# A change to a kernel

A Trainium2 kernel in raw Bass. Each change is traced through the code before it is run; then its result is given, and at the end why.

## The inputs

The reference program's inputs, by name, type and shape:

~~~text
x: float32 [4, 512, 256]
ctx_1024: float32 [4, 64, 256]
L0_attn_lambdas: float32 [6, 1, 1, 256]
L0_attn_k_A: float32 [256, 64]
L0_attn_k_B: float32 [64, 256]
L0_attn_g_A: float32 [256, 128]
L0_attn_g_B: float32 [128, 256]
L0_attn_w_A: float32 [256, 64]
L0_attn_w_B: float32 [64, 256]
L0_attn_w_miu: float32 [1, 1, 256]
L0_attn_a_A: float32 [256, 64]
L0_attn_a_B: float32 [64, 256]
L0_attn_a_time: float32 [1, 1, 256]
L0_attn_x_A: float32 [256, 192]
L0_attn_x_B: float32 [6, 32, 256]
L0_attn_x_miu: float32 [1, 1, 256]
L0_attn_x_time: float32 [4, 64]
L0_attn_gn_gamma: float32 [256]
L0_attn_gn_beta: float32 [256]
L0_attn_rW: float32 [256, 256]
L0_attn_kW: float32 [256, 256]
L0_attn_vW: float32 [256, 256]
L0_attn_oW: float32 [256, 256]
L0_xattn_Wq: float32 [16, 256, 16]
L0_xattn_bq: float32 [16, 16]
L0_xattn_Wk: float32 [16, 256, 16]
L0_xattn_bk: float32 [16, 16]
L0_xattn_Wv: float32 [16, 256, 16]
L0_xattn_bv: float32 [16, 16]
L0_xattn_Wo: float32 [256, 256]
L0_xattn_bo: float32 [256]
L0_ffn_Wg: float32 [256, 8]
L0_ffn_bg: float32 [8]
L0_ffn_W1: float32 [8, 256, 1024]
L0_ffn_W2: float32 [8, 256, 1024]
L0_ffn_W3: float32 [8, 1024, 256]
L1_attn_in_proj_w: float32 [4, 256, 1024]
L1_attn_conv_w: float32 [4, 512, 4]
L1_attn_conv_b: float32 [4, 512]
L1_attn_x_proj_w: float32 [4, 512, 48]
L1_attn_dt_proj_w: float32 [4, 16, 512]
L1_attn_dt_proj_b: float32 [4, 512]
L1_attn_A_log: float32 [4, 512, 16]
L1_attn_D: float32 [4, 512]
L1_attn_out_proj_w: float32 [4, 512, 256]
L1_attn_ln_w: float32 [4, 256]
L1_attn_ln_b: float32 [4, 256]
L1_xattn_fm_w: float32 [16, 16]
L1_xattn_fm_b: float32 [16]
L1_xattn_fc_w: float32 [256, 512]
L1_xattn_fc_b: float32 [256]
L1_ffn_ln1_g: float32 [256]
L1_ffn_ln1_b: float32 [256]
L1_ffn_w1: float32 [1024, 256]
L1_ffn_b1: float32 [1024]
L1_ffn_ln2_g: float32 [1024]
L1_ffn_ln2_b: float32 [1024]
L1_ffn_w2: float32 [256, 1024]
L1_ffn_b2: float32 [256]
~~~

## The kernel

This version passes the check below. Parts that the changes do not touch are left out, as marked.

~~~python
from contextlib import ExitStack
import numpy as np
import concourse.bass as bass
from concourse import mybir
F32 = mybir.dt.float32
BF16 = mybir.dt.bfloat16
U32 = mybir.dt.uint32
I32 = mybir.dt.int32
ALU = mybir.AluOpType
ACT = mybir.ActivationFunctionType
AX = mybir.AxisListType
ds, ts = bass.ds, bass.ts
P = 128
B, T, D = 4, 512, 256
TOK = B * T
NT = TOK // P
TPB = T // P
DC = D // P
LN_EPS = 1e-5
class Steps:
    def __init__(self, sem, names, before=0):
        self.sem, self.names, self.next, self.before = sem, names.split(), 0, before
# ... lines 23 to 27 left out
    def at(self, name, turn=0):
        return self.sem, (turn + self.before) * len(self.names) + self.names.index(name) + 2
    def done(self, turn=0):
# ... lines 31 to 34 left out
    def sb(name, shape, dt=F32):
        return ctx.enter_context(nc.sbuf_tensor(name, shape, dt))
    def pb(name, shape, dt=F32):
        return ctx.enter_context(nc.psum_tensor(name, shape, dt))
    def sem(name):
        return ctx.enter_context(nc.semaphore(name))
# ... lines 41 to 44 left out
def begin(eng, *steps):
    for s in steps:
        eng.sem_inc(s.sem, 1 + s.before * len(s.names))
def full(t):
    return t[tuple(slice(None) for _ in t.shape)]
# ... lines 50 to 52 left out
    sb, pb, sem = memory(nc, ctx)
    m = Shared()
    m.x = sb("x", [P, NT, D])
    m.ident = sb("ident", [P, P])
# ... lines 57 to 72 left out
    sb, pb, sem = memory(nc, ctx)
# ... lines 74 to 82 left out
    at = np.arange(width)
# ... lines 84 to 133 left out
LN_VECTOR, LN_SCALAR = "lnstats lnmean lneps lnrstd lnout", "lnsqrt"
class ln_buffers:
    def __init__(self, sb, name, n):
        self.n = n
        self.stats, self.mv = sb(f"{name}_stats", [P, n, 6]), sb(f"{name}_mv", [P, n, 2])
        self.sd, self.rstd = sb(f"{name}_sd", [P, n]), sb(f"{name}_rstd", [P, n])
def ln_vector(nc, v, m, dve, act, turn, ln, src, dst, eps=LN_EPS, pre="ln"):
    ln_statistics(nc, v, m, dve, turn, ln, src, eps, pre)
    ln_normalise(nc, v, dve, act, turn, ln, src, dst, pre)
def ln_statistics(nc, v, m, dve, turn, ln, src, eps=LN_EPS, pre="ln"):
# ... lines 144 to 153 left out
def ln_normalise(nc, v, dve, act, turn, ln, src, dst, pre="ln"):
# ... lines 155 to 160 left out
def ln_scalar(nc, a, dve, act, turn, ln, pre="ln"):
    a.wait_ge(*dve.at(pre + "eps", turn))
    nc.scalar.activation(ln.sd[:, :], ln.sd[:, :], ACT.Sqrt).then_inc(*act(pre + "sqrt"))
# ... lines 164 to 176 left out
def rwkv_features(nc, g, m):
    with ExitStack() as ctx:
        sb, pb, sem = memory(nc, ctx)
# ... lines 180 to 189 left out
        xs = sb("rf_xs", [P, TPB, D])
        xT = sb("rf_xT", [P, DC, T + 1])
# ... lines 192 to 203 left out
        bank = [pb(f"rf_p{i}", [P, 512]) for i in range(8)]
        weights_in, x_staged = sem("rf_weights_in"), sem("rf_x_staged")
        zeroed = sem("rf_zeroed")
        signal = lambda name, steps: Steps(sem(f"rf_{name}"), steps, 2)
# ... lines 208 to 274 left out
                    nc.vector.scalar_tensor_tensor(wide(yw), wide(yw), 0.0, wide(e1), ALU.max, ALU.add).then_inc(*dve_t("sp"))
# ... lines 276 to 487 left out
def rwkv_scan(nc, g, m):
# ... lines 489 to 492 left out
    with ExitStack() as ctx:
        sb, pb, sem = memory(nc, ctx)
# ... lines 495 to 515 left out
        bank = [pb(f"rs_p{i}", [P, 512]) for i in range(8)]
# ... lines 517 to 520 left out
        signal = lambda name, steps: Steps(sem(f"rs_{name}"), steps, 1)
        each = lambda name: " ".join(f"{name}{h}" for h in heads) + " "
# ... lines 523 to 527 left out
        dvf, acf = signal("vector_f", "cum dif left right base end"), signal("scalar_f", "ep em")
        pes, dvs, acs = signal("tensor_s", "s0 s1 s2 s3 y"), signal("vector_s", "s0 s1 s2 s3 carry"), signal("scalar_s", "y")
# ... lines 530 to 541 left out
        with nc.Block() as block:
# ... lines 543 to 705 left out
            def _(t):
# ... lines 707 to 735 left out
                def body(it, state=True):
# ... lines 737 to 775 left out
                    for q in range(NCH):
                        s = slice(CH * q, CH * q + CH)
                        for h in heads:
                            hp, po = half[h]
                            hc = slice(h * N1, (h + 1) * N1)
# ... lines 781 to 801 left out
        sb, pb, sem = memory(nc, ctx)
# ... lines 803 to 805 left out
        gn, ln = ln_buffers(sb, "ro_gn", NG), ln_buffers(sb, "ro_ln", TPB)
# ... lines 807 to 809 left out
        bank = [pb(f"ro_p{i}", [P, 512]) for i in range(4)]
        weights_in = sem("ro_weights_in")
        signal = lambda name, steps: Steps(sem(f"ro_{name}"), steps, 1)
# ... lines 813 to 896 left out
HC = H2 // DC
def cross_attention(nc, g, m):
    UN = TPB * DC
    NPAIR = HC // 2
    NE = 4
    LAG = 3
    with ExitStack() as ctx:
        sb, pb, sem = memory(nc, ctx)
# ... lines 905 to 912 left out
        xs = sb("ca_xs", [P, TPB, D])
        xT, qT = sb("ca_xT", [P, DC, T]), sb("ca_qT", [P, DC, T])
# ... lines 915 to 918 left out
        mx, sm = sb("ca_mx", [P, NE, HC]), sb("ca_sm", [P, NE, HC])
        E, A = sb("ca_E", [P, NE, HC, SK]), sb("ca_A", [P, NE, HC, SK])
        aT = sb("ca_aT", [P, DC, NPAIR, T])
        oT = sb("ca_oT", [P, DC, T])
        ln = ln_buffers(sb, "ca_ln", TPB)
        bank = [pb(f"ca_p{i}", [P, 512]) for i in range(8)]
        context_in, weights_in = sem("ca_context_in"), sem("ca_weights_in")
        us = range(UN)
        signal = lambda name, steps: Steps(sem(f"ca_{name}"), steps, 1)
# ... lines 928 to 952 left out
                    nc.gpsimd.tensor_copy(xs[:, :, :], m.x[:, ds(TPB * b, TPB), :]).then_inc(*pool_h("xs"))
# ... lines 954 to 984 left out
                    def at(u):
                        a.wait_ge(*pe_u.at(f"at{u}", b))
                        tl, c = u // DC, u % DC
                        nc.scalar.activation(aT[:, c, :, tl * P:(tl + 1) * P], bank[6 + u % 2][:, :].rearrange("p (j n) -> p j n", j=NPAIR), ACT.Copy).then_inc(*act_u(f"at{u}"))
# ... lines 989 to 1089 left out
                    def at(u):
                        t.wait_ge(*pool_u.at(f"nm{u}", b))
                        if u == 0:
                            t.wait_ge(*dve_t.at("res", b - 1))
                        if u >= 2:
                            t.wait_ge(*act_u.at(f"at{u - 2}", b))
                        for j in range(NPAIR):
                            i = nc.tensor.transpose(bank[6 + u % 2][:, j * P:(j + 1) * P], A[:, u % NE, 2 * j:2 * j + 2, :].rearrange("p h s -> p (h s)"), m.ident[:, :])
                        i.then_inc(*pe_u(f"at{u}"))
# ... lines 1099 to 1137 left out
def expert_memory(nc, ctx, m):
    sb, pb, sem = memory(nc, ctx)
    m.rows_in = nc.dram_tensor("expert_rows", [SLOTS, D], F32, kind="Internal").ap()
    m.rows_out = nc.dram_tensor("expert_results", [SLOTS + 1, D], F32, kind="Internal").ap()
# ... lines 1142 to 1145 left out
    m.w_in = [sem(f"me_w_in{e}") for e in range(NE5)]
# ... lines 1147 to 1149 left out
def moe_route(nc, g, m):
    with ExitStack() as ctx:
        sb, pb, sem = memory(nc, ctx)
# ... lines 1153 to 1155 left out
        first = sb("mr_first", [P, E8, NT])
        expert = sb("mr_expert", [P, NT, E8])
        xs, xT = sb("mr_xs", [P, TPB, D]), sb("mr_xT", [P, DC, T])
# ... lines 1159 to 1163 left out
        before, seq = sb("mr_before", [P, E8, NT]), sb("mr_seq", [P, NT, E8])
        tot = sb("mr_tot", [P, E8, NT])
        pick = sb("mr_pick", [P, 2, NT, E8])
        pos, over, slot = sb("mr_pos", [P, 2, NT]), sb("mr_over", [P, 2, NT]), sb("mr_slot", [P, 2, NT])
        bank = [pb(f"mr_p{i}", [P, 512]) for i in range(4)]
# ... lines 1169 to 1174 left out
        act2 = Steps(sem("mr_scalar2"), "exp")
        dve2 = Steps(sem("mr_vector2"), "top topi topf hot label tot scan before seq pick pos over cap slot1 slot2 slot "
                     "idx diff one w1 w2")
        with nc.Block() as block:
# ... lines 1179 to 1194 left out
                    nc.gpsimd.tensor_copy(xs[:, :, :], m.x[:, ds(TPB * b, TPB), :]).then_inc(*pool("xs"))
# ... lines 1196 to 1225 left out
            def _(v):
# ... lines 1227 to 1229 left out
                tt, tsc = nc.vector.tensor_tensor, nc.vector.tensor_scalar
# ... lines 1231 to 1268 left out
                nc.vector.tensor_reduce(full(pos), full(pick), AX.X, ALU.add).then_inc(*dve2("pos"))
# ... lines 1270 to 1288 left out
def moe_experts(nc, g, m):
    NE, FC = NE5, FC5
    disp, outs, W12, W3, w_in = m.rows_in, m.rows_out, m.W12, m.W3, m.w_in
    TURNS = E8 // NE
    with ExitStack() as ctx:
        sb, pb, sem = memory(nc, ctx)
# ... lines 1295 to 1300 left out
        ln = ln_buffers(sb, "me_ln", TPB)
        bank = [pb(f"me_p{i}", [P, 512]) for i in range(8)]
# ... lines 1303 to 1309 left out
        dve2 = Steps(sem("me_vector2"), "y1 y2 " + LN_VECTOR)
        act2 = Steps(sem("me_scalar2"), LN_SCALAR)
        idx = lambda k, i: bass.IndirectOffsetOnAxis(ap=m.slot[:, k, i:i + 1], axis=0)
        with nc.Block() as block:
# ... lines 1314 to 1327 left out
            def _(po):
# ... lines 1329 to 1334 left out
                for e in es:
                    po.wait_ge(o_out[e], 32 * TURNS + 32)
# ... lines 1337 to 1340 left out
            def _(a):
# ... lines 1342 to 1344 left out
                with a.Fori(0, TURNS) as i:
                    for e in es:
# ... lines 1347 to 1362 left out
                        nc.scalar.activation(oe[e][0:CT[2][1], 2, :], bank[7][0:CT[2][1], 0:D], ACT.Copy).then_inc(*act(f"o{e}"))
# ... lines 1364 to 1370 left out
            def _(v):
# ... lines 1372 to 1379 left out
                v.wait_ge(*dve.turns(TURNS))
# ... lines 1381 to 1392 left out
            def _(t):
                begin(t, pe)
                with t.Fori(0, TURNS) as i:
                    for e in es:
# ... lines 1397 to 1402 left out
                        for c in range(DC):
                            for q, (s0, n) in enumerate(CT):
                                s = nc.tensor.transpose(bank[c][:, s0:s0 + n], xe[e][0:n, q, c * P:(c + 1) * P], m.ident[0:n, 0:n])
                        s.then_inc(*pe(f"xT{e}"))
                        t.wait_ge(w_in[e], 48 * i + 48)
# ... lines 1408 to 1422 left out
        sb, pb, sem = memory(nc, ctx)
# ... lines 1424 to 1429 left out
NL6, DI, DSTATE, DCONV, DTR = 4, 512, 16, 4, 16
MC = DI // P
SPLIT = 8
SU, CU = DSTATE // SPLIT, 2
NBUF, NBC = 4, 3
def mamba(nc, g, m):
    TURNS = NL6 * B
    UN = SPLIT * MC // CU
    us = range(UN)
    assert MC == B
    with ExitStack() as ctx:
        sb, pb, sem = memory(nc, ctx)
        scratch = nc.dram_tensor("mamba_BC", [TURNS, 2 * DSTATE, T], F32, kind="Internal").ap()
        stash = nc.dram_tensor("mamba_x", [P, NT, D], F32, kind="Internal").ap()
        in_w, out_w = sb("mb_in_w", [P, DC, 2 * DI]), sb("mb_out_w", [P, MC, D])
        xp_w, dt_w = sb("mb_xp_w", [P, MC, DTR + 2 * DSTATE]), sb("mb_dt_w", [DTR, DI])
        convd, diagD = sb("mb_convd", [P, MC * DCONV, P]), sb("mb_diagD", [P, MC, P])
        colv = sb("mb_columns", [P, NL6 * MC, 2])
# ... lines 1448 to 1454 stand in the diff
        yg0, yg1 = sb("mb_yg0", [P, 2, CU, T]), sb("mb_yg1", [P, CU, T])
        poly, lnv = sb("mb_poly", [P, MC, T]), sb("mb_lnv", [P, MC, T])
        z = upad[:, :, DCONV - 1:]
        pr = sb("mb_pr", [DTR + 2 * DSTATE, T])
# ... lines 1459 to 1473 stand in the diff
        per = lambda *names: " ".join(f"{n}{k}{c}" for k in us for c in "ab" for n in names)
# ... lines 1475 to 1486 stand in the diff
        def sz(turn, c):
            return sz1[:, turn % 2, c - CU, :] if c >= CU else sz0[:, c, :]
        def yg(turn, c):
            return yg1[:, c - CU, :] if c >= CU else yg0[:, turn % 2, c, :]
        def buffer(k, it):
            return BC[(UN * it + k) % NBC]
        def layer(turn):
            return turn // B
        def tiles(turn, i=0, n=TPB):
            at = TPB * (turn % B) + i
            return m.x[:, at:at + n, :]
        def row(turn, i):
            return m.x[:, TPB * (turn % B) + i, :]
        def colj(j, c, k):
            return colv[:, MC * layer(j) + c, k:k + 1]
        with nc.Block() as block:
            @block.sync
            def _(sp):
                def input_weights(l):
                    sp.dma_start(full(in_w), g["L1_attn_in_proj_w"][l].rearrange("(c p) n -> p c n", p=P)).then_inc(iw_in, 16)
                    sp.dma_start(full(convd), g["mamba_taps"][l]).then_inc(cw_in, 16)
                def skips(l):
                    sp.dma_start(full(diagD), g["mamba_skips"][l]).then_inc(dd_in, 16)
                def feature_weights(l):
                    sp.dma_start(full(xp_w), g["L1_attn_x_proj_w"][l].rearrange("(c p) n -> p c n", p=P)).then_inc(w_in, 16)
                    sp.dma_start(full(dt_w), g["L1_attn_dt_proj_w"][l]).then_inc(w_in, 16)
                def tail_weights(l):
                    sp.dma_start(full(out_w), g["L1_attn_out_proj_w"][l].rearrange("(c p) n -> p c n", p=P)).then_inc(ow_in, 16)
                def affine_weights(l):
                    sp.dma_start(full(lnw), g["L1_attn_ln_w"][l:l + 1, :].rearrange("o n -> (o n)").partition_broadcast(P)).then_inc(lw_in, 16)
                    sp.dma_start(full(lnb), g["L1_attn_ln_b"][l:l + 1, :].rearrange("o n -> (o n)").partition_broadcast(P)).then_inc(lw_in, 16)
                def load_bc(k, it):
                    e = k % HALF
                    src = scratch[it:it + 1, :, :].rearrange("o (x n) t -> (o x) n t", x=2)[:, SU * e:SU * (e + 1), :].partition_broadcast(P)
                    sp.dma_start(full(buffer(k, it)), src).then_inc(bc_in[(UN * it + k) % NBC], 16)
                def store_bc(j):
                    sp.wait_ge(*acf.at("pr", j))
                    sp.dma_start(scratch[j:j + 1, :, :].rearrange("o n t -> (o n) t"), pr[DTR:, :]).then_inc(bc_out, 16)
                for dst, src in ((full(A), g["L1_attn_A_log"].rearrange("l (c p) n -> p (l c) n", p=P)),
                                 (full(colv), g["mamba_columns"])):
                    sp.dma_start(dst, src).then_inc(all_in, 16)
# ... lines 1528 to 1530 left out
                sp.dma_start(stash, full(m.x)).then_inc(stashed, 16)
                store_bc(0)
                sp.wait_ge(bc_out, 16)
                for k in range(NBC):
                    load_bc(k, 0)
                for it in range(TURNS):
                    j, l = it + 1, layer(it)
                    more, ending = j < TURNS, l + 1 < NL6
                    for k in range(NBC, UN):
                        kb, tb = before(k, it, NBC)
                        sp.wait_ge(*pos.at(f"hc{kb}b", tb))
# ... lines 1542 to 1545 left out
                        if k == 8 and it % B == 1:
                            sp.wait_ge(*pot.at("lb", B * l - 1))
# ... lines 1548 to 1550 left out
                        if k == 11 and it % B == 2 and ending:
                            sp.wait_ge(*ppf.at("d3", j))
                            feature_weights(l + 1)
                        if k == 13 and it % B == 2 and ending:
                            sp.wait_ge(*ppf.at("z3", j))
                            input_weights(l + 1)
                        if k == 13 and it % B == 3 and ending:
                            sp.wait_ge(*pps.at("D1", it))
                            skips(l + 1)
                    if more:
                        sp.wait_ge(bc_out, 16 * j + 16)
                        for k in range(NBC):
# ... lines 1563 to 1572 stand in the diff
            @block.gpsimd
# ... lines 1574 to 1580 stand in the diff
                def large_part(j):
# ... lines 1582 to 1588 stand in the diff
                    po.wait_ge(*pof.at("pl", j))
                    tt(delta[:, j % 2, :, :], full(lnv), full(poly), ALU.add).then_inc(*pof("dl"))
                def rate_input(j):
                    po.wait_ge(*pof.at("dl", j))
                    tt(full(poly), delta[:, j % 2, :, :], u[:, j % 2, :, :], ALU.mult).then_inc(*pof("du"))
                def affine(turn):
                    spread = lambda r: r[:, :].rearrange("p (o n) -> p o n", o=1).broadcast_to([P, TPB, D])
                    po.wait_ge(*dvt.at("lnrstd", turn))
                    for i in range(TPB):
                        s = nc.gpsimd.tensor_scalar(row(turn, i), row(turn, i), ln.mv[:, i, 0:1], ln.rstd[:, i:i + 1], ALU.subtract, ALU.mult)
                    s.then_inc(*pot("ln"))
                    po.wait_ge(lw_in, 32 * layer(turn) + 32)
                    po.wait_ge(*pot.at("ln", turn))
# ... lines 1602 to 1611 stand in the diff
                        for c, part in enumerate("ab"):
                            po.wait_ge(*dvs.at(f"sc{k}{part}", it))
                            hk = h[k % NBUF][:, c, :, :]
                            tt(hk, hk, buffer(k, it)[:, 1, :, :], ALU.mult).then_inc(*pos(f"hc{k}{part}"))
                        if it + 1 < TURNS and k == 10:
                            large_part(it + 1)
                        if it + 1 < TURNS and k == 11:
                            small_part(it + 1)
                        if it + 1 < TURNS and k == 12:
                            rate_sum(it + 1)
                        if it + 1 < TURNS and k == 13:
                            rate_input(it + 1)
# ... lines 1624 to 1638 stand in the diff
                        i = av(xT[:, c, :], bank[c][:, :], ACT.Copy)
                    i.then_inc(*acf("xT"))
                def copy_u(j, c):
                    if c == 0:
                        a.wait_ge(*pof.at("pl", j - 1))
                    a.wait_ge(*ppf.at(f"u{c}", j))
                    av(upad[:, c, DCONV - 1:], bank[c % 2][:, :], ACT.Copy).then_inc(*acf(f"u{c}"))
                def silu_u(j, c):
                    if c == 0:
                        a.wait_ge(*pps.at("D1", j - 2))
                        a.wait_ge(*pof.at("du", j - 2))
                    a.wait_ge(*ppf.at(f"v{c}", j))
                    av(u[:, j % 2, c, :], bank[c % 2][:, :], ACT.Silu, bias=colj(j, c, CB)).then_inc(*acf(f"v{c}"))
                def silu_z(j, c):
                    a.wait_ge(*(dvg.at("gate1", j - 2) if c >= CU else dvg.at("gate0", j - 1)))
                    a.wait_ge(*ppf.at(f"z{c}", j))
                    av(sz(j, c), bank[c % 2][:, :], ACT.Silu).then_inc(*acf(f"z{c}"))
                def copy_pr(j):
                    a.wait_ge(*ppf.at("pr", j))
                    a.wait_ge(bc_out, 16 * j)
                    av(pr[:, :], bank[0][0:DTR + 2 * DSTATE, :], ACT.Copy).then_inc(*acf("pr"))
                def softplus1(j, cs):
                    if cs[0] == 0:
                        a.wait_ge(*acs.at(f"dA{UN - 1}b", j - 2))
                        a.wait_ge(*pof.at("du", j - 2))
                    for c in cs:
                        a.wait_ge(*ppf.at(f"d{c}", j))
                        av(z[:, c, :], bank[1 - c % 2][:, :], ACT.Abs, bias=colj(j, c, DTB))
                        av(delta[:, j % 2, c, :], bank[1 - c % 2][:, :], ACT.Relu, bias=colj(j, c, DTB)).then_inc(*acf(f"d{c}"))
                def softplus2(j):
                    a.wait_ge(*acf.at("d3", j))
                    av(z, z, ACT.Exp, scale=-1.0).then_inc(*acf("ze"))
                    a.wait_ge(*acf.at("ze", j))
                    a.wait_ge(*pof.at("dl", j - 1))
                    av(full(lnv), z, ACT.Ln, bias=1.0).then_inc(*acf("ln"))
                    a.wait_ge(*acf.at("ln", j))
                    av(full(lnv), full(lnv), ACT.Relu, bias=shift[:, 0:1]).then_inc(*acf("mx"))
# ... lines 1676 to 1684 stand in the diff
                    for c, part in enumerate("ab"):
                        a.wait_ge(*dvs.at(f"bx{kb}{part}", tb))
                        av(du[c][:, :], poly[:, half * CU + c, :], ACT.Copy).then_inc(*acd(f"du{half}{part}"))
                def residual(turn):
                    a.wait_ge(*ppt.at("out", turn))
                    a.wait_ge(stashed, 16)
                    for half in range(2):
                        i = av(tiles(turn, 2 * half, 2), bank[half][:, :].rearrange("p (t n) -> p t n", t=2), ACT.Copy)
                    i.then_inc(*act_("res"))
# ... lines 1694 to 1716 stand in the diff
                    for k in us:
                        e, half = k % HALF, k // HALF
                        if k == 0:
                            a.wait_ge(*pof.at("dl", it))
                        kb, tb = before(k, it, 2)
                        for c, part in enumerate("ab"):
                            a.wait_ge(*dvs.at(f"sc{kb}{part}", tb))
                            for s in range(SU):
                                mc, n = half * CU + c, e * SU + s
                                i = av(dA[k % 2][:, c, s, 1:], delta[:, it % 2, mc, 1:], ACT.Exp, scale=A[:, MC * layer(it) + mc, n:n + 1])
                            i.then_inc(*acs(f"dA{k}{part}"))
# ... lines 1728 to 1737 left out
                        if more and k == 7:
                            copy_pr(j)
                        if more and k == 8:
                            softplus1(j, (0, 1))
                        if more and k == 9:
                            softplus1(j, (2, 3))
                            softplus2(j)
                        if more and k in (11, 12):
                            silu_z(j, 2 * k - 22)
# ... lines 1747 to 1762 stand in the diff
                flat = lambda t: t.rearrange("p s t -> p (s t)")
                begin(v, dvf, dvs, dvg, dvt, dve2)
                v.wait_ge(prepared, 2)
                nc.vector.memset(shift[:, 0:1], -float(np.log1p(SMALL)))
                nc.vector.memset(shift[:, 1:2], -(3.0 ** 0.5) / 4.0)
                nc.vector.memset(shift[:, 2:3], LN_EPS)
                nc.vector.memset(shift[:, 3:4], 13.0 / 16.0)
                tsc(full(A), full(A), -1.0, None, ALU.mult).then_inc(prepared, 1)
                v.wait_ge(prepared, 3)
                def clip(j):
                    v.wait_ge(*acf.at("ln", j))
                    tsc(z, z, SMALL, None, ALU.min).then_inc(*dvf("zs"))
                def gate(it, half):
                    v.wait_ge(*pps.at(f"y{HALF * half + HALF - 1}", it))
                    v.wait_ge(*ppt.at("out", it - 2))
                    v.wait_ge(*acf.at("z3", it))
                    for c in range(CU):
                        i = tt(yg(it, half * CU + c), ybank[c][:, :], sz(it, half * CU + c), ALU.mult)
                    i.then_inc(*dvg(f"gate{half}"))
                def statistics(turn):
                    v.wait_ge(*act_.at("res", turn))
                    v.wait_ge(*pot.at("ln", turn - 1))
                    for i in range(TPB):
                        s = nc.vector.bn_stats(ln.stats[:, i, :], row(turn, i))
                    s.then_inc(*dvt("lnstats"))
                    v.wait_ge(*dvt.at("lnstats", turn))
                    for i in range(TPB):
                        s = nc.vector.bn_aggr(ln.mv[:, i, :], ln.stats[:, i, :])
                    s.then_inc(*dvt("lnmean"))
# ... lines 1792 to 1798 stand in the diff
                    for k in us:
                        half = k // HALF
                        kb, tb = before(k, it, NBUF)
                        v.wait_ge(*pps.at(f"y{kb}", tb))
                        wait_bc(v, k, it)
                        for c, part in enumerate("ab"):
                            kp, tp = (k, it) if c else before(k, it, 1)
                            if k % HALF == 0:
                                v.wait_ge(*acd.at(f"du{half}{part}", it))
                            v.wait_ge(*dvs.at(f"sc{kp}{'ab'[1 - c]}", tp))
                            tt(full(bx), du[c][:, :].rearrange("p (o t) -> p o t", o=1).broadcast_to([P, SU, T]),
                               buffer(k, it)[:, 0, :, :], ALU.mult).then_inc(*dvs(f"bx{k}{part}"))
                            v.wait_ge(*dvs.at(f"bx{k}{part}", it))
                            v.wait_ge(*acs.at(f"dA{k}{part}", it))
                            nc.vector.tensor_tensor_scan(flat(h[k % NBUF][:, c, :, :]), flat(dA[k % 2][:, c, :, :]), flat(full(bx)), 0.0,
                                                         ALU.mult, ALU.add).then_inc(*dvs(f"sc{k}{part}"))
                        if it and k == 0:
                            gate(it - 1, 1)
                        if k == HALF:
                            gate(it, 0)
                        if more and k == 9:
                            clip(j)
                        if it > 1 and k == 2:
# ... lines 1822 to 1853 stand in the diff
                def u_part(j, c):
                    if c == 0:
                        t.wait_ge(iw_in, 16 * layer(j) + 16)
                    t.wait_ge(*acf.at(f"u{c - 2}" if c >= 2 else "xT", j))
                    inner(bank[c % 2], c * P).then_inc(*ppf(f"u{c}"))
                def conv_part(j, c):
                    if c == 0:
                        t.wait_ge(cw_in, 16 * layer(j) + 16)
                    t.wait_ge(*acf.at(f"v{c - 2}" if c >= 2 else "u3", j))
                    product(nc, bank[c % 2][:, :], [(convd[:, c * DCONV + k, :], upad[:, c, k:k + T]) for k in range(DCONV)]).then_inc(*ppf(f"v{c}"))
                def z_part(j, c):
                    t.wait_ge(*acf.at(f"z{c - 2}" if c >= 2 else "d3", j))
                    inner(bank[c % 2], DI + c * P).then_inc(*ppf(f"z{c}"))
                def projection(j):
                    t.wait_ge(*acf.at("v3", j))
                    t.wait_ge(w_in, 32 * layer(j) + 32)
                    product(nc, bank[0][0:DTR + 2 * DSTATE, :], [(xp_w[:, c, :], u[:, j % 2, c, :]) for c in range(MC)]).then_inc(*ppf("pr"))
                def rate(j, cs):
                    for c in cs:
                        t.wait_ge(*acf.at(f"d{c - 2}" if c >= 2 else "pr", j))
                        mm(bank[1 - c % 2][:, :], dt_w[:, c * P:(c + 1) * P], pr[0:DTR, :], start=True, stop=True).then_inc(*ppf(f"d{c}"))
                def out(turn, free):
                    t.wait_ge(*dvg.at("gate1", turn))
                    t.wait_ge(*free)
                    t.wait_ge(ow_in, 16 * layer(turn) + 16)
                    for q in range(TPB):
                        i = product(nc, bank[q // 2][:, (q % 2) * D:(q % 2 + 1) * D],
                                    [(m.ident[:, :], row(turn, q))] + [(yg(turn, c)[:, q * P:(q + 1) * P], out_w[:, c, :]) for c in range(MC)])
                    i.then_inc(*ppt("out"))
# ... lines 1883 to 1888 stand in the diff
                rate(0, range(MC))
                for c in range(MC):
                    z_part(0, c)
                x_part(1)
                for it in range(TURNS):
                    j = it + 1
                    more = j < TURNS
                    for k in us:
                        e, half = k % HALF, k // HALF
                        if e == 0:
                            t.wait_ge(*(dvg.at("gate0", it) if half else dvg.at("gate1", it - 1)))
                            t.wait_ge(dd_in, 16 * layer(it) + 16)
                            for c in range(CU):
                                i = mm(ybank[c][:, :], diagD[:, half * CU + c, :], u[:, it % 2, half * CU + c, :], start=True, stop=False)
                            i.then_inc(*pps(f"D{half}"))
                        for c, part in enumerate("ab"):
                            t.wait_ge(*pos.at(f"hc{k}{part}", it))
                            for s in range(SU):
                                i = mm(ybank[c][:, :], m.ident[:, :], h[k % NBUF][:, c, s, :], start=False, stop=e == HALF - 1 and s == SU - 1)
                        i.then_inc(*pps(f"y{k}"))
# ... lines 1909 to 1916 left out
                        if more and k == 5:
                            rate(j, (0, 1))
                        if more and k == 6:
                            rate(j, (2, 3))
# ... lines 1921 to 1923 left out
                        if it and k == 10:
                            out(it - 1, acf.at("z3", j if more else it))
                        if j + 1 < TURNS and k == 13:
                            x_part(j + 1)
                t.wait_ge(*act_.at("res", TURNS - 2))
                out(TURNS - 1, acf.at("z3", TURNS - 1))
def feature_attention(nc, g, m):
    UN = TPB * DC
    NPAIR = HC // 2
    NE = 4
    LAG = 3
    FO = 2 * D // P
    with ExitStack() as ctx:
        sb, pb, sem = memory(nc, ctx)
# ... lines 1938 to 1944 left out
        xs, xT = sb("fa_xs", [P, TPB, D]), sb("fa_xT", [P, DC, T])
# ... lines 1946 to 1950 left out
        mx, sm = sb("fa_mx", [P, NE, HC]), sb("fa_sm", [P, NE, HC])
        E, A = sb("fa_E", [P, NE, HC, SK]), sb("fa_A", [P, NE, HC, SK])
        aT = sb("fa_aT", [P, DC, NPAIR, T])
        oT = sb("fa_oT", [P, FO, T])
        ln = ln_buffers(sb, "fa_ln", TPB)
        bank = [pb(f"fa_p{i}", [P, 512]) for i in range(8)]
        context_in, weights_in, negated, mapped = sem("fa_context_in"), sem("fa_weights_in"), sem("fa_negated"), sem("fa_mapped")
        us = range(UN)
        signal = lambda name, steps: Steps(sem(f"fa_{name}"), steps, 1)
# ... lines 1960 to 1965 left out
        with nc.Block() as block:
# ... lines 1967 to 1977 left out
            def _(po):
                begin(po, pool_h, pool_u)
                po.wait_ge(context_in, 32)
                def stage(b):
                    hold(po, m, pe_h.at("xT", b - 1))
                    nc.gpsimd.tensor_copy(cx[:, :], ctx2[:, ds(b, 1), :].rearrange("p o n -> p (o n)"))
                    nc.gpsimd.tensor_copy(xs[:, :, :], m.x[:, ds(TPB * b, TPB), :]).then_inc(*pool_h("xs"))
                def body(b, following=True):
                    for u in us:
# ... lines 1987 to 1989 left out
                        nc.gpsimd.tensor_tensor(A[:, u % NE, :, :], E[:, u % NE, :, :],
                                                sm[:, u % NE, :].rearrange("p (h o) -> p h o", o=1).broadcast_to([P, HC, SK]), ALU.mult).then_inc(*pool_u(f"nm{u}"))
# ... lines 1992 to 2020 left out
                    def at(u):
                        a.wait_ge(*pe_u.at(f"at{u}", b))
                        tl, c = u // DC, u % DC
                        nc.scalar.activation(aT[:, c, :, tl * P:(tl + 1) * P], bank[6 + u % 2][:, :].rearrange("p (j n) -> p j n", j=NPAIR), ACT.Copy).then_inc(*act_u(f"at{u}"))
# ... lines 2025 to 2133 left out
                    def at(u):
                        t.wait_ge(*pool_u.at(f"nm{u}", b))
                        if u == 0:
                            t.wait_ge(*dve_t.at("res", b - 1))
                        if u >= 2:
                            t.wait_ge(*act_u.at(f"at{u - 2}", b))
                        for j in range(NPAIR):
                            i = nc.tensor.transpose(bank[6 + u % 2][:, j * P:(j + 1) * P], flat(A[:, u % NE, 2 * j:2 * j + 2, :]), m.ident[:, :])
                        i.then_inc(*pe_u(f"at{u}"))
# ... lines 2143 to 2177 left out
def quantised_ffn(nc, g, m):
    HF = 1024
    FC = HF // P
    with ExitStack() as ctx:
        sb, pb, sem = memory(nc, ctx)
# ... lines 2183 to 2196 left out
        stats, mv, sd, rstd = (sb(f"qf_{n}", s) for n, s in (("stats", [P, TPB, 2, 6]), ("mv", [P, TPB, 2]), ("sd", [P, TPB]), ("rstd", [P, TPB])))
        bank = [pb(f"qf_p{i}", [P, 512]) for i in range(4)]
# ... lines 2199 to 2204 left out
        each = lambda name: " ".join(f"{name}{q}" for q in tl)
        signal = lambda name, steps: Steps(sem(f"qf_{name}"), steps, 2)
# ... lines 2207 to 2209 left out
        act1, act2 = signal("scalar_1", "ansqrt q h1T " + each("g")), signal("scalar_2", "bnsqrt " + each("q") + " " + each("h2T") + " cnsqrt")
        dve1 = signal("vector_1", pre("an", LN_VECTOR) + " g1 b1n " + quant("a") + " " + each("e"))
        dve_st = signal("vector_stats", "bnstats bnmean bneps")
        dve2 = signal("vector_2", "bnrstd " + each("bnout") + " " + each("g2_") + " " + quant("b") + " res b2 " + pre("cn", LN_VECTOR))
        pool2 = signal("pool_2", each("b2n"))
        row = lambda n, w: rows[n][:, :].rearrange("p (o n) -> p o n", o=1).broadcast_to([P, TPB, w])
        with nc.Block() as block:
# ... lines 2217 to 2283 left out
            def _(v):
                begin(v, dve1, dve2, dve_st, ws)
                tt, stt, tsc = nc.vector.tensor_tensor, nc.vector.scalar_tensor_tensor, nc.vector.tensor_scalar
# ... lines 2287 to 2360 left out
                nc.vector.tensor_copy(identb[:, :], m.ident[:, :]).then_inc(*ws("ident"))
# ... lines 2362 to 2479 left out
~~~

## The check

Each version is built for the chip and then run in the instruction-level simulator with its race detector on. The run must end, and the outputs must be finite and agree with the reference within bounds. A version can fail by a data race, a semaphore race, a deadlock, NaN or inf, wrong values, a read of memory that it has not written, or a refusal by the build. The simulator fills memory that was never written with NaN and refuses most reads of bytes that still belong to an earlier tile.

## Change 1, to the kernel above

~~~diff
--- before.py
+++ after.py
@@ -1448,7 +1448,7 @@
         A = sb("mb_A", [P, NL6 * MC, DSTATE])
         shift = sb("mb_shift", [P, 4])
         lnw, lnb = sb("mb_lnw", [P, D]), sb("mb_lnb", [P, D])
-        xs, xT = sb("mb_xs", [P, TPB, D]), sb("mb_xT", [P, DC, T])
+        xT = sb("mb_xT", [P, DC, T])
         upad = sb("mb_upad", [P, MC, T + DCONV - 1])
         u, delta = sb("mb_u", [P, 2, MC, T]), sb("mb_delta", [P, 2, MC, T])
         sz0, sz1 = sb("mb_sz0", [P, CU, T]), sb("mb_sz1", [P, 2, CU, T])
@@ -1459,15 +1459,16 @@
         BC = [sb(f"mb_BC{i}", [P, 2, SU, T]) for i in range(NBC)]
         dA = [sb(f"mb_dA{i}", [P, CU, SU, T]) for i in range(2)]
         h = [sb(f"mb_h{i}", [P, CU, SU, T]) for i in range(NBUF)]
-        ln, fln = ln_buffers(sb, "mb_ln", TPB), ln_buffers(sb, "mb_fln", NT)
+        ln = ln_buffers(sb, "mb_ln", TPB)
+        fln = [ln_buffers(sb, f"mb_fln{i}", 2 * TPB) for i in range(2)]
         ybank = [pb(f"mb_y{i}", [P, 512]) for i in range(CU)]
         du = [pb(f"mb_du{i}", [P, 512]) for i in range(CU)]
         bx = pb("mb_bx", [P, SU, T])
         bank = [pb(f"mb_p{i}", [P, 512]) for i in range(2)]
         CB, DTB = 0, 1
         HALF = UN // 2
-        all_in, iw_in, cw_in, w_in, ow_in, dd_in, stashed, lw_in, back, bc_out, prepared, staged = (
-            sem(f"mb_{n}") for n in ("all_in", "iw_in", "cw_in", "w_in", "ow_in", "dd_in", "stashed", "lw_in", "back", "bc_out", "prepared", "staged"))
+        all_in, iw_in, cw_in, w_in, ow_in, dd_in, stashed, lw_in, back, bc_out, prepared, padded = (
+            sem(f"mb_{n}") for n in ("all_in", "iw_in", "cw_in", "w_in", "ow_in", "dd_in", "stashed", "lw_in", "back", "bc_out", "prepared", "padded"))
         bc_in = [sem(f"mb_bc_in{i}") for i in range(NBC)]
         cs, ms = range(CU), range(MC)
         each = lambda *names: " ".join(f"{n}{c}" for c in ms for n in names)
@@ -1475,12 +1476,12 @@
         signal = lambda name, steps, before=2: Steps(sem(f"mb_{name}"), steps, before)
         ppf, ppt = signal("tensor_f", f"xT {each('u')} {each('v')} pr {each('d')} {each('z')}"), signal("tensor_t", "out")
         pps = signal("tensor_s", "D0 " + " ".join(f"y{k}" for k in us[:HALF]) + " D1 " + " ".join(f"y{k}" for k in us[HALF:]))
-        acf = signal("scalar_f", f"xT {each('u')} {each('v')} pr {each('d')} ze ln mx {each('z')} sh sq xs")
+        acf = signal("scalar_f", f"xT {each('u')} {each('v')} pr {each('d')} ze ln mx {each('z')}")
         acs, act_ = signal("scalar_s", per("dA")), signal("scalar_t", "res lnsqrt")
         dvf, dvs = signal("vector_f", "zs"), signal("vector_s", per("bx", "sc"))
-        acd, dvg = signal("scalar_d", "du0a du0b du1a du1b"), signal("vector_g", "gate0 gate1")
+        acq, acd, dvg = signal("scalar_q", "sh sq"), signal("scalar_d", "du0a du0b du1a du1b"), signal("vector_g", "gate0 gate1")
         dvt = signal("vector_t", "lnstats lnmean lnrstd")
-        pof, pos, pot = signal("pool_f", "ll pl dl du"), signal("pool_s", per("hc")), signal("pool_t", "ln lw lb", B)
+        pof, pos, pot = signal("rate", "ll pl dl du"), signal("pool_s", per("hc")), signal("affine", "ln lw lb", B)
         dve2, act2 = Steps(sem("mb_vector2"), "res " + LN_VECTOR), Steps(sem("mb_scalar2"), LN_SCALAR)
         def before(k, it, n):
             return (k - n, it) if k >= n else (k - n + UN, it - 1)
@@ -1563,10 +1564,10 @@
                             kb, tb = before(k, j, NBC)
                             sp.wait_ge(*pos.at(f"hc{kb}b", tb))
                             load_bc(k, j)
-                sp.wait_ge(*acs.at(f"dA{UN - 1}b", TURNS - 1))
+                sp.wait_ge(*pps.at("D1", TURNS - 1))
                 sp.wait_ge(*pof.at("du", TURNS - 1))
                 sp.wait_ge(stashed, 16)
-                sp.dma_start(delta[:, :, :, :].rearrange("p a c t -> p (a c t)"), stash.rearrange("p t d -> p (t d)")).then_inc(back, 16)
+                sp.dma_start(u[:, :, :, :].rearrange("p a c t -> p (a c t)"), stash.rearrange("p t d -> p (t d)")).then_inc(back, 16)
             def wait_bc(eng, k, it):
                 n = UN * it + k
                 eng.wait_ge(bc_in[n % NBC], 16 * (n // NBC) + 16)
@@ -1574,7 +1575,7 @@
             def _(po):
                 tt = nc.gpsimd.tensor_tensor
                 begin(po, pof, pos, pot)
-                nc.gpsimd.memset(upad[:, :, 0:DCONV - 1], 0.0)
+                nc.gpsimd.memset(upad[:, :, 0:DCONV - 1], 0.0).then_inc(padded, 1)
                 for i in range(2):
                     s = nc.gpsimd.memset(dA[i][:, :, :, 0:1], 0.0)
                 s.then_inc(prepared, 1)
@@ -1582,7 +1583,7 @@
                     po.wait_ge(*acf.at("mx", j))
                     tt(full(lnv), full(lnv), delta[:, j % 2, :, :], ALU.add).then_inc(*pof("ll"))
                 def small_part(j):
-                    po.wait_ge(*acf.at("sq", j))
+                    po.wait_ge(*acq.at("sq", j))
                     tt(full(poly), full(poly), z, ALU.mult).then_inc(*pof("pl"))
                 def rate_sum(j):
                     po.wait_ge(*pof.at("ll", j))
@@ -1602,10 +1603,6 @@
                     tt(tiles(turn), tiles(turn), spread(lnw), ALU.mult).then_inc(*pot("lw"))
                     po.wait_ge(*pot.at("lw", turn))
                     tt(tiles(turn), tiles(turn), spread(lnb), ALU.add).then_inc(*pot("lb"))
-                large_part(0)
-                small_part(0)
-                rate_sum(0)
-                rate_input(0)
                 for it in range(TURNS):
                     for k in us:
                         wait_bc(po, k, it)
@@ -1624,15 +1621,10 @@
                         if it > 1 and k == 3:
                             affine(it - 2)
                 affine(TURNS - 2)
-                affine(TURNS - 1)
             @block.scalar
             def _(a):
                 av = nc.scalar.activation
-                begin(a, acf, acs, acd, act_, act2)
-                def stage_x(j):
-                    a.wait_ge(*pot.at("lb", j - B))
-                    a.wait_ge(*ppf.at("xT", j - 1))
-                    av(full(xs), tiles(j), ACT.Copy).then_inc(*acf("xs"))
+                begin(a, acf, acs, acq, acd, act_, act2)
                 def copy_x(j):
                     a.wait_ge(*ppf.at("xT", j))
                     for c in range(DC):
@@ -1676,9 +1668,9 @@
                 def softplus3(j):
                     a.wait_ge(*dvf.at("zs", j))
                     a.wait_ge(*acd.at("du1b", j - 1))
-                    av(full(poly), z, ACT.Square, scale=3.0 ** -0.5, bias=shift[:, 1:2]).then_inc(*acf("sh"))
-                    a.wait_ge(*acf.at("sh", j))
-                    av(full(poly), full(poly), ACT.Identity, bias=shift[:, 3:4]).then_inc(*acf("sq"))
+                    av(full(poly), z, ACT.Square, scale=3.0 ** -0.5, bias=shift[:, 1:2]).then_inc(*acq("sh"))
+                    a.wait_ge(*acq.at("sh", j))
+                    av(full(poly), full(poly), ACT.Identity, bias=shift[:, 3:4]).then_inc(*acq("sq"))
                 def inputs(it, half):
                     kb, tb = before(half * HALF, it, 1)
                     a.wait_ge(*pof.at("du", it))
@@ -1694,23 +1686,20 @@
                 def root(turn):
                     a.wait_ge(*dvt.at("lnmean", turn))
                     av(ln.sd[:, :], ln.mv[:, :, 1], ACT.Sqrt, bias=shift[:, 2:3]).then_inc(*act_("lnsqrt"))
-                a.wait_ge(all_in, 32)
-                av(full(A), full(A), ACT.Exp).then_inc(prepared, 1)
-                a.wait_ge(prepared, 3)
-                a.wait_ge(*ppf.at("xT", -1))
-                av(full(xs), tiles(0), ACT.Copy).then_inc(staged, 1)
                 copy_x(0)
                 for c in ms:
                     copy_u(0, c)
+                a.wait_ge(all_in, 32)
+                av(full(A), full(A), ACT.Exp).then_inc(prepared, 1)
                 for c in ms:
                     silu_u(0, c)
                 copy_pr(0)
+                a.wait_ge(prepared, 3)
                 softplus1(0, ms)
                 softplus2(0)
+                softplus3(0)
                 for c in ms:
                     silu_z(0, c)
-                softplus3(0)
-                stage_x(1)
                 for it in range(TURNS):
                     j = it + 1
                     more = j < TURNS
@@ -1747,16 +1736,15 @@
                             silu_z(j, 2 * k - 21)
                         if more and k == 12:
                             softplus3(j)
-                            if j + 1 < TURNS:
-                                stage_x(j + 1)
                         if it > 1 and k == 1:
                             root(it - 2)
                         if it and k == 13:
                             residual(it - 1)
                 root(TURNS - 2)
+                ln_scalar(nc, a, dve2, act2, 0, fln[0])
                 residual(TURNS - 1)
                 root(TURNS - 1)
-                ln_scalar(nc, a, dve2, act2, 0, fln)
+                ln_scalar(nc, a, dve2, act2, 1, fln[1])
             @block.vector
             def _(v):
                 tt, stt, tsc = nc.vector.tensor_tensor, nc.vector.scalar_tensor_tensor, nc.vector.tensor_scalar
@@ -1792,7 +1780,41 @@
                 def inverse(turn):
                     v.wait_ge(*act_.at("lnsqrt", turn))
                     nc.vector.reciprocal(ln.rstd[:, :], ln.sd[:, :]).then_inc(*dvt("lnrstd"))
+                def first_rate():
+                    v.wait_ge(*acf.at("mx", 0))
+                    tt(full(lnv), full(lnv), delta[:, 0, :, :], ALU.add).then_inc(*pof("ll"))
+                    v.wait_ge(*acq.at("sq", 0))
+                    tt(full(poly), full(poly), z, ALU.mult).then_inc(*pof("pl"))
+                    v.wait_ge(*pof.at("ll", 0))
+                    v.wait_ge(*pof.at("pl", 0))
+                    tt(delta[:, 0, :, :], full(lnv), full(poly), ALU.add).then_inc(*pof("dl"))
+                    v.wait_ge(*pof.at("dl", 0))
+                    tt(full(poly), delta[:, 0, :, :], u[:, 0, :, :], ALU.mult).then_inc(*pof("du"))
+                def last_affine():
+                    turn = TURNS - 1
+                    spread = lambda r: r[:, :].rearrange("p (o n) -> p o n", o=1).broadcast_to([P, TPB, D])
+                    v.wait_ge(*pot.at("lb", turn - 1))
+                    v.wait_ge(*dvt.at("lnrstd", turn))
+                    for i in range(TPB):
+                        s = tsc(row(turn, i), row(turn, i), ln.mv[:, i, 0:1], ln.rstd[:, i:i + 1], ALU.subtract, ALU.mult)
+                    s.then_inc(*pot("ln"))
+                    v.wait_ge(lw_in, 32 * layer(turn) + 32)
+                    v.wait_ge(*pot.at("ln", turn))
+                    tt(tiles(turn), tiles(turn), spread(lnw), ALU.mult).then_inc(*pot("lw"))
+                    v.wait_ge(*pot.at("lw", turn))
+                    tt(tiles(turn), tiles(turn), spread(lnb), ALU.add).then_inc(*pot("lb"))
+                def add_input(i):
+                    first = 2 * TPB * i
+                    v.wait_ge(*pot.at("lb", TURNS - 4 + 2 * i + 1))
+                    v.wait_ge(back, 16)
+                    tt(m.x[:, first:first + 2 * TPB, :].rearrange("p t d -> p (t d)"), m.x[:, first:first + 2 * TPB, :].rearrange("p t d -> p (t d)"),
+                       u[:, i, :, :].rearrange("p c t -> p (c t)"), ALU.add).then_inc(*dve2("res"))
+                def last_norm(i):
+                    v.wait_ge(*dve2.at("res", i))
+                    x = lambda n: m.x[:, 2 * TPB * i + n, :]
+                    ln_vector(nc, v, m, dve2, act2, i, fln[i], x, x)
                 clip(0)
+                first_rate()
                 for it in range(TURNS):
                     j = it + 1
                     more = j < TURNS
@@ -1822,32 +1844,30 @@
                             inverse(it - 2)
                         if it and k == 15:
                             statistics(it - 1)
+                inverse(TURNS - 2)
+                add_input(0)
                 gate(TURNS - 1, 1)
-                inverse(TURNS - 2)
+                last_norm(0)
                 statistics(TURNS - 1)
                 inverse(TURNS - 1)
-                v.wait_ge(*pot.at("lb", TURNS - 1))
-                v.wait_ge(back, 16)
-                tt(m.x[:, :, :].rearrange("p t d -> p (t d)"), m.x[:, :, :].rearrange("p t d -> p (t d)"),
-                   delta[:, :, :, :].rearrange("p a c t -> p (a c t)"), ALU.add).then_inc(*dve2("res"))
-                x = lambda i: m.x[:, i, :]
-                ln_vector(nc, v, m, dve2, act2, 0, fln, x, x)
+                last_affine()
+                add_input(1)
+                last_norm(1)
             @block.tensor
             def _(t):
                 mm = nc.tensor.matmul
                 begin(t, ppf, pps, ppt)
                 def x_part(j):
                     if j == 0:
-                        t.wait_ge(staged, 1)
                         t.wait_ge(m.consts_in, m.n_consts)
                     else:
-                        t.wait_ge(*acf.at("xs", j - 1))
+                        t.wait_ge(*pot.at("lb", j - B))
                         t.wait_ge(*acf.at("z3", j - 1))
                     if j > 2:
                         t.wait_ge(*act_.at("res", j - 3))
                     for c in range(DC):
                         for q in range(TPB):
-                            i = nc.tensor.transpose(bank[c][:, q * P:(q + 1) * P], xs[:, q, c * P:(c + 1) * P], m.ident[:, :])
+                            i = nc.tensor.transpose(bank[c][:, q * P:(q + 1) * P], m.x[:, TPB * (j % B) + q, c * P:(c + 1) * P], m.ident[:, :])
                     i.then_inc(*ppf("xT"))
                 def inner(bk, f0):
                     return product(nc, bk[:, :], [(in_w[:, k, f0:f0 + P], xT[:, k, :]) for k in range(DC)])
@@ -1883,6 +1903,7 @@
                 x_part(0)
                 for c in range(MC):
                     u_part(0, c)
+                t.wait_ge(padded, 1)
                 for c in range(MC):
                     conv_part(0, c)
                 projection(0)
~~~

### Trace

1. Hunks in order.
- `xs` (4 KiB per partition) is removed. `fln` becomes two `ln_buffers` of 8 tiles each.
- `staged` is removed and `padded` added. `acf` loses `sh sq xs`, and a new `acq` holds `sh sq`. `pof` and `pot` are renamed.
- Sync: the stash returns into `u` instead of `delta`, after `D1` instead of the last `dA`.
- Pool: the `upad` memset increments `padded`, `small_part` waits on `acq`, and turn 0 of the rate and affine(15) leave.
- Scalar: `stage_x` is gone, the start is reordered, and there are two `ln_scalar` calls.
- Vector: gains `first_rate`, `last_affine`, `add_input` and `last_norm`.
- Tensor: transposes read `m.x`; there are new waits on `lb` and `padded`.

2. Counts. `at` gives (turn+before)·len+index+2, and `begin` gives 1+before·len.
- `acq`: begin 5, `sh` 0 is 6, `sq` 0 is 7. It is in `begin(a, ...)`.
- `acf` order is xT, u, v, pr, d, ze, ln, mx, z. The scalar calls at turn 0 follow it, with `softplus3(0)` now touching only `acq` between `mx` and `z0`. In the loop, z at k = 11, 12 ends the turn, and `softplus3` at 12 uses `acq`. The body of `Steps.__call__` is left out.

3. `pof` now has two incrementing engines. Can Vector's `ll` land before Pool's begin of 9? `first_rate` waits `acf.at("mx", 0)`. Before that, Scalar's `copy_u(0, 0)` waited `pof.at("pl", -1)` = 1·4+1+2 = 7, which only begin's 9 can meet. So Vector's 10, 11, 12, 13 come after it. Can Pool's `ll` of turn 1 (value 14) come before Vector's `du` (13)? Pool reaches `large_part(1)` at k = 10, after waiting `sc0a`. The scan for `sc0a` follows `bx0a`, which waits `du0a`, and `inputs` waits `pof.at("du", 0)`. The two sets of increments are therefore in sequence.

4. `first_rate` data.
- `ll` reads `lnv` and `delta[:, 0]`; `mx` is later in `acf` than `d0..d3`, so both are written.
- `pl` reads `poly` and `z`: `sq` 0 is behind `zs` 0, from `clip(0)`.
- `dl` waits `ll` and `pl`. `du` waits `dl`, then overwrites `poly`, which `dl` had read.
- `u[:, 0]` was written at `v0..v3`.

The operands are fp32 in SBUF, starting at partition 0, so the Trainium skill's differing-quadrant hazard does not arise. Later reuse: `copy_u(1, 0)` waits `pl` 0 before writing `z`; `softplus2(1)` waits `dl` 0 before `lnv`; `silu_u(2, 0)` waits `du` 0 before `u[:, 0]`; `softplus3(1)` waits `du1b` 0 before `poly`.

5. Scalar start. Does anything use unfinished constants? `copy_x` and `copy_u` need only PSUM, `xT` and `upad`. `silu_u` uses `colv`, after `a.wait_ge(all_in, 32)`. `softplus1` and later come after `prepared` 3, which covers `shift` and the negated `A`. Could `prepared` cycle? Vector waits for 2: Pool's memset and Scalar's Exp. That Exp needs `u0..u3` from Tensor and the DMA, neither of which needs Vector's work. `clip(0)` needs `ln` 0, after Scalar passes 3. No cycle. `softplus3(0)` waits `zs` 0 and `du1b` of -1, value 9, which is begin's own.

6. The pad. `conv_part(0, c)` reads `upad[:, c, k:k + T]`, columns 0 to 2 included. Pool's memset increments `padded` on the instruction itself, and Tensor waits 1 before the convolutions. Scalar writes only columns from 3 on, so the pad stays zero.

7. Transposes from `m.x`. It is `sb("x", [P, NT, D])`, fp32 by default like `ident`, and each slice is [128, 128]: legal. Who wrote tile group j % 4?
- j = 1..3: `lb` of -3..-1 is 7, 10, 13; begin of `pot` gives 1+4·3 = 13. The data is the phase's input.
- j = 4: `lb` 0 = 16, reached after affine(0)'s three increments.
- j = 15: `lb` 11.

Does that wait deadlock? `x_part(it + 2)` at k = 13 needs `lb` it-2, which Pool makes at k = 3 of the same `it`. That needs `root(it - 2)` at Scalar k = 1 and `inverse`, earlier in Vector's loop. It closes.

Who overwrites while Tensor reads? `residual(j)` waits `ppt.at("out", j)`. `out(j)` is later in Tensor's queue, and the Trainium skill's tensor engine page says matmuls start and complete in program order. The affine for that tile comes after the residual.

For j = 0, the input must be complete from the previous phase. Pool's first memset here writes freshly allocated SBUF after only `begin`, which needs phases to be separated. The lines at the block boundary are not printed.

8. PSUM `bank` for `x_part(j)`. The waits on `z3` j-1 and `res` j-3 remain. At it = 5, x_part(7) needs z3 of 6 (Scalar k = 12) and res 4 (Scalar k = 13, after out(4) at Tensor k = 10). Both come forward without needing x_part(7). The dropped `xs` wait guarded only the removed buffer.

9. The stash into `u`. 4096 fp32 per partition equals 16·256. Readers of `u`: projection (earlier on Tensor), the D products, and `du` on Pool (turn 0's on Vector). The DMA waits `D1` of 15, the final `u` matmul, and `du` of 15. Could it start early on `u[:, 0]`? Its last D, turn 14, is earlier in the same queue. `add_input` waits `back` 16, the full count. The slice `u[:, i]` is 2048 elements, tiles 8i to 8i+7, the flat order of the stash.

10. `add_input(0)` waits `lb` of 16-4+1 = 13, so tile groups 0 and 1 (turns 12, 13) are final. Pool's affine(14) writes tiles 8 to 11, disjoint. Does `back` depend on Vector's delayed `gate(15, 1)`? `D1` needs `gate0` 15, issued at k = 8; Sync's last loads need `hc12b`. Neither needs `gate1`. `add_input(1)` waits `lb` 15.

11. Tail cycle check, by engine.
- Vector: inverse(14), add 0, gate, norm 0, statistics(15), inverse(15), last_affine, add 1, norm 1.
- Scalar: root(14), sqrt 0, residual(15), root(15), sqrt 1.

Scalar's sqrt 0 waits `lneps` 0, given in norm 0, before Vector waits for the root. residual(15) waits out(15), needing `gate1` 15, already issued, and `res` 14, done at k = 13. statistics(15) waits `res` 15 and `ln` 14. The orders agree.

12. `last_affine`. It waits `lb` 14, so Pool's increments of `pot` are finished before Vector's 16th group. `ln.mv` and `rstd` are covered by `lnrstd` 15. Pool's reads of turn 14's `mv` ended before `ln` 14, which statistics(15) awaits. `lw_in` 128 is layer 3's. Each in-place step waits the previous one. `dve2`, twice through six names, begins at 1: `res` 0 is 2, `lneps` 1 is 11. `fln` holds 8 tiles per half and `last_norm` supplies 8. The inside of `ln_statistics` is left out, with its signature unchanged.

13. Weighing. No fault remains open. The riskiest new access is Tensor's read of `m.x` in `x_part`, closed by `t.wait_ge(*pot.at("lb", j - B))` on the writing side and `residual`'s wait on `out` on the overwriting side. The shared `pof` is next, closed by `copy_u`'s wait on `pl` of -1 and by the chain from `du` 0 through `du0a` and `sc0a`. The forecast is that the version passes, with residual doubt in the unprinted `Steps` lines and the phase boundary.

Verdict before the run: it passes the check (chance of passing: 88 in 100).

### Result

The version passed the check.

## Why change 1 passed

A near version failed with a semaphore race:

~~~text
SemaphoreRace: DVE (I-14079) increments semaphore 199:mb_affine from 58 to 59 and is not ordered after Pool (I-7647)'s wait for it >= 57, which can be met by Pool (I-7645) (incremented it to 57) and also by this update: on hardware the wait may pass after either.
~~~

From that version to this one:

~~~diff
--- before.py
+++ after.py
@@ -1794,4 +1794,5 @@
                     turn = TURNS - 1
                     spread = lambda r: r[:, :].rearrange("p (o n) -> p o n", o=1).broadcast_to([P, TPB, D])
+                    v.wait_ge(*pot.at("lb", turn - 1))
                     v.wait_ge(*dvt.at("lnrstd", turn))
                     for i in range(TPB):
~~~

The easiest place to break is `last_affine`, which moves turn 15's affine from Pool to Vector and so gives `pot` (semaphore `mb_affine`) a second incrementing engine. `pot` has three steps and a start of 13, so turn 14 makes `ln` 56, `lw` 57, `lb` 58, and turn 15 begins with `ln` 59.

The line that keeps it right is `v.wait_ge(*pot.at("lb", turn - 1))`, a wait for 58. Pool issues that increment only after its own `po.wait_ge(*pot.at("lw", turn))`, a wait for 57, has passed.

The near version lacks only this line. There `last_affine` is held by `lnrstd` 15, which goes back through `statistics(15)` to `v.wait_ge(*pot.at("ln", turn - 1))`, only 56. Vector's increment from 58 to 59 therefore had no order after Pool's wait for 57, as the message says: I-7645 or I-14079 could meet it. Nor was it ordered after Pool's increment to 57, which that wait counts. The rule: a wait must not be meetable by an increment that is ordered neither after it nor after the increments that it counted.

The other semaphore to which this change gave a second incrementing engine, `pof`, stays in sequence. Scalar's wait on `pl` of -1 needs Pool's start of 9 before Vector adds 10 to 13. Pool's 14 comes after a chain from `du` 0 through `du0a` and the scan.

On a chip. No chip run of this version is shown, and a pass in the simulator leaves that open.

The trace in hindsight. The forecast was right. Step 12 decided it: "It waits `lb` 14, so Pool's increments of `pot` are finished" names the very line that the near version lacks. It did not, however, say which Pool wait was at stake.

Step 8 is false in "guarded only the removed buffer": `stage_x` waited `pot.at("lb", j - B)`, so the `xs` wait also carried that order, which the direct wait on `lb` in `x_part` now supplies.

Steps 2, 3, 9, 10 and 12 recount correctly. Step 7 left the phase boundary open, step 12 the inside of `ln_statistics`, and step 13 the unprinted `Steps` lines; step 11's order of `lneps` before the root rests on left-out lines too. The pass settles these for the checker.

To carry over. When the last turn of a sequence moves to another engine but keeps incrementing the same semaphore, check that the new engine's first increment waits for a value reached only after every earlier wait on that semaphore, in any engine, has passed, or at least after the increments that those waits counted.
